# Last-tile Gram computed from pairs of samples over four PSUM banks, with its realignment, unfold and pair-picking shared between ScalarE and VectorE

A Trainium2 kernel in raw Bass, reviewed for correctness before it was run.

## The reference

~~~python
import numpy as np
import jax
import jax.numpy as jnp
def _softmax(x, axis=-1):
    return jax.nn.softmax(x, axis=axis)
def _gelu(x):
    return jax.nn.gelu(x, approximate=True)
def _silu(x):
    return jax.nn.silu(x)
def _sigmoid(x):
    return jax.nn.sigmoid(x)
def _layernorm(x, axis=-1, eps=1e-05):
    m = jnp.mean(x, axis=axis, keepdims=True)
    v = jnp.var(x, axis=axis, keepdims=True)
    return (x - m) / jnp.sqrt(v + eps)
def _scatter_add(tgt, idx, src, axis=0):
    return tgt.at[idx].add(src)
def _segment_sum(src, seg, n):
    return jax.ops.segment_sum(src, seg, n)
kernel_name = 'mk_dlrm_tower_d1_rec_r8_b9d384'
def setup_inputs(seed: int=0):
    np.random.seed(seed)
    _w = jnp.asarray
    def _rec_inputs():
        import jax
        import jax.numpy as jnp
        _tk = jax.random.key(seed)
        dense_ctx = jax.random.normal(jax.random.fold_in(_tk, 190), (2048, 16), jnp.float32)
        ids = jnp.stack([jax.random.randint(jax.random.fold_in(_tk, 200 + f), (2048,), 0, v, jnp.int32) for f, v in enumerate([1250, 12500, 1000, 1250, 1000, 1000, 1000, 1250, 1000, 1000, 1250, 1250, 12500, 12500, 1000, 12500, 12500, 1250, 1000, 12500, 1250, 12500, 12500, 1250, 1000, 1250, 1000, 1000, 1250, 1000, 1000, 1250])], axis=1)
        tbl_0 = 0.05 * jax.random.normal(jax.random.fold_in(_tk, 500 + 0), (1250, 256), jnp.float32)
        tbl_1 = 0.05 * jax.random.normal(jax.random.fold_in(_tk, 500 + 1), (12500, 256), jnp.float32)
        tbl_2 = 0.05 * jax.random.normal(jax.random.fold_in(_tk, 500 + 2), (1000, 256), jnp.float32)
        tbl_3 = 0.05 * jax.random.normal(jax.random.fold_in(_tk, 500 + 3), (1250, 256), jnp.float32)
        tbl_4 = 0.05 * jax.random.normal(jax.random.fold_in(_tk, 500 + 4), (1000, 256), jnp.float32)
        tbl_5 = 0.05 * jax.random.normal(jax.random.fold_in(_tk, 500 + 5), (1000, 256), jnp.float32)
        tbl_6 = 0.05 * jax.random.normal(jax.random.fold_in(_tk, 500 + 6), (1000, 256), jnp.float32)
        tbl_7 = 0.05 * jax.random.normal(jax.random.fold_in(_tk, 500 + 7), (1250, 256), jnp.float32)
        tbl_8 = 0.05 * jax.random.normal(jax.random.fold_in(_tk, 500 + 8), (1000, 256), jnp.float32)
        tbl_9 = 0.05 * jax.random.normal(jax.random.fold_in(_tk, 500 + 9), (1000, 256), jnp.float32)
        tbl_10 = 0.05 * jax.random.normal(jax.random.fold_in(_tk, 500 + 10), (1250, 256), jnp.float32)
        tbl_11 = 0.05 * jax.random.normal(jax.random.fold_in(_tk, 500 + 11), (1250, 256), jnp.float32)
        tbl_12 = 0.05 * jax.random.normal(jax.random.fold_in(_tk, 500 + 12), (12500, 256), jnp.float32)
        tbl_13 = 0.05 * jax.random.normal(jax.random.fold_in(_tk, 500 + 13), (12500, 256), jnp.float32)
        tbl_14 = 0.05 * jax.random.normal(jax.random.fold_in(_tk, 500 + 14), (1000, 256), jnp.float32)
        tbl_15 = 0.05 * jax.random.normal(jax.random.fold_in(_tk, 500 + 15), (12500, 256), jnp.float32)
        tbl_16 = 0.05 * jax.random.normal(jax.random.fold_in(_tk, 500 + 16), (12500, 256), jnp.float32)
        tbl_17 = 0.05 * jax.random.normal(jax.random.fold_in(_tk, 500 + 17), (1250, 256), jnp.float32)
        tbl_18 = 0.05 * jax.random.normal(jax.random.fold_in(_tk, 500 + 18), (1000, 256), jnp.float32)
        tbl_19 = 0.05 * jax.random.normal(jax.random.fold_in(_tk, 500 + 19), (12500, 256), jnp.float32)
        tbl_20 = 0.05 * jax.random.normal(jax.random.fold_in(_tk, 500 + 20), (1250, 256), jnp.float32)
        tbl_21 = 0.05 * jax.random.normal(jax.random.fold_in(_tk, 500 + 21), (12500, 256), jnp.float32)
        tbl_22 = 0.05 * jax.random.normal(jax.random.fold_in(_tk, 500 + 22), (12500, 256), jnp.float32)
        tbl_23 = 0.05 * jax.random.normal(jax.random.fold_in(_tk, 500 + 23), (1250, 256), jnp.float32)
        tbl_24 = 0.05 * jax.random.normal(jax.random.fold_in(_tk, 500 + 24), (1000, 256), jnp.float32)
        tbl_25 = 0.05 * jax.random.normal(jax.random.fold_in(_tk, 500 + 25), (1250, 256), jnp.float32)
        tbl_26 = 0.05 * jax.random.normal(jax.random.fold_in(_tk, 500 + 26), (1000, 256), jnp.float32)
        tbl_27 = 0.05 * jax.random.normal(jax.random.fold_in(_tk, 500 + 27), (1000, 256), jnp.float32)
        tbl_28 = 0.05 * jax.random.normal(jax.random.fold_in(_tk, 500 + 28), (1250, 256), jnp.float32)
        tbl_29 = 0.05 * jax.random.normal(jax.random.fold_in(_tk, 500 + 29), (1000, 256), jnp.float32)
        tbl_30 = 0.05 * jax.random.normal(jax.random.fold_in(_tk, 500 + 30), (1000, 256), jnp.float32)
        tbl_31 = 0.05 * jax.random.normal(jax.random.fold_in(_tk, 500 + 31), (1250, 256), jnp.float32)
        _rk = jax.random.fold_in(_tk, 7)
        W_top1 = 0.0441942 * jax.random.normal(jax.random.fold_in(_tk, 801), (512, 512), jnp.float32)
        W_top2 = 0.0441942 * jax.random.normal(jax.random.fold_in(_tk, 802), (512, 256), jnp.float32)
        W_top3 = 0.0625 * jax.random.normal(jax.random.fold_in(_tk, 803), (256, 1), jnp.float32)
        b_top1 = jnp.zeros((512,), jnp.float32)
        b_top2 = jnp.zeros((256,), jnp.float32)
        return (dense_ctx, ids, tbl_0, tbl_1, tbl_2, tbl_3, tbl_4, tbl_5, tbl_6, tbl_7, tbl_8, tbl_9, tbl_10, tbl_11, tbl_12, tbl_13, tbl_14, tbl_15, tbl_16, tbl_17, tbl_18, tbl_19, tbl_20, tbl_21, tbl_22, tbl_23, tbl_24, tbl_25, tbl_26, tbl_27, tbl_28, tbl_29, tbl_30, tbl_31, W_top1, b_top1, W_top2, b_top2, W_top3)
    dense_ctx, ids, tbl_0, tbl_1, tbl_2, tbl_3, tbl_4, tbl_5, tbl_6, tbl_7, tbl_8, tbl_9, tbl_10, tbl_11, tbl_12, tbl_13, tbl_14, tbl_15, tbl_16, tbl_17, tbl_18, tbl_19, tbl_20, tbl_21, tbl_22, tbl_23, tbl_24, tbl_25, tbl_26, tbl_27, tbl_28, tbl_29, tbl_30, tbl_31, W_top1, b_top1, W_top2, b_top2, W_top3 = _rec_inputs()
    def _L0_rec_setup():
        import jax, jax.numpy as jnp
        import numpy as np
        B, N, D = (1024, 32, 256)
        key = jax.random.key(seed)
        x = jax.random.normal(key, (B, N, D), dtype=jnp.float32)
        return {'x': x}
    _L0_rec_all = _L0_rec_setup()
    _L0_rec_in = {k: v for k, v in _L0_rec_all.items() if k in ()}
    del _L0_rec_all
    return {'dense_ctx': dense_ctx, 'ids': ids, 'tbl_0': tbl_0, 'tbl_1': tbl_1, 'tbl_2': tbl_2, 'tbl_3': tbl_3, 'tbl_4': tbl_4, 'tbl_5': tbl_5, 'tbl_6': tbl_6, 'tbl_7': tbl_7, 'tbl_8': tbl_8, 'tbl_9': tbl_9, 'tbl_10': tbl_10, 'tbl_11': tbl_11, 'tbl_12': tbl_12, 'tbl_13': tbl_13, 'tbl_14': tbl_14, 'tbl_15': tbl_15, 'tbl_16': tbl_16, 'tbl_17': tbl_17, 'tbl_18': tbl_18, 'tbl_19': tbl_19, 'tbl_20': tbl_20, 'tbl_21': tbl_21, 'tbl_22': tbl_22, 'tbl_23': tbl_23, 'tbl_24': tbl_24, 'tbl_25': tbl_25, 'tbl_26': tbl_26, 'tbl_27': tbl_27, 'tbl_28': tbl_28, 'tbl_29': tbl_29, 'tbl_30': tbl_30, 'tbl_31': tbl_31, 'W_top1': W_top1, 'b_top1': b_top1, 'W_top2': W_top2, 'b_top2': b_top2, 'W_top3': W_top3}
def reference(dense_ctx, ids, tbl_0, tbl_1, tbl_2, tbl_3, tbl_4, tbl_5, tbl_6, tbl_7, tbl_8, tbl_9, tbl_10, tbl_11, tbl_12, tbl_13, tbl_14, tbl_15, tbl_16, tbl_17, tbl_18, tbl_19, tbl_20, tbl_21, tbl_22, tbl_23, tbl_24, tbl_25, tbl_26, tbl_27, tbl_28, tbl_29, tbl_30, tbl_31, W_top1, b_top1, W_top2, b_top2, W_top3):
    import jax
    import jax.numpy as jnp
    def _L0_rec_ref(x):
        import jax, jax.numpy as jnp
        import numpy as np
        B, N, D = (1024, 32, 256)
        b, n, d = x.shape
        iu, ju = jnp.triu_indices(n, k=1)
        dots = jnp.einsum('bnd,bmd->bnm', x, x)
        return dots[:, iu, ju]
    e = jnp.stack([tbl_0[ids[:, 0]], tbl_1[ids[:, 1]], tbl_2[ids[:, 2]], tbl_3[ids[:, 3]], tbl_4[ids[:, 4]], tbl_5[ids[:, 5]], tbl_6[ids[:, 6]], tbl_7[ids[:, 7]], tbl_8[ids[:, 8]], tbl_9[ids[:, 9]], tbl_10[ids[:, 10]], tbl_11[ids[:, 11]], tbl_12[ids[:, 12]], tbl_13[ids[:, 13]], tbl_14[ids[:, 14]], tbl_15[ids[:, 15]], tbl_16[ids[:, 16]], tbl_17[ids[:, 17]], tbl_18[ids[:, 18]], tbl_19[ids[:, 19]], tbl_20[ids[:, 20]], tbl_21[ids[:, 21]], tbl_22[ids[:, 22]], tbl_23[ids[:, 23]], tbl_24[ids[:, 24]], tbl_25[ids[:, 25]], tbl_26[ids[:, 26]], tbl_27[ids[:, 27]], tbl_28[ids[:, 28]], tbl_29[ids[:, 29]], tbl_30[ids[:, 30]], tbl_31[ids[:, 31]]], axis=1)
    z = _L0_rec_ref(e)
    z = z.reshape(z.shape[0], -1)
    h = jnp.concatenate([z, dense_ctx], axis=1)
    h = jnp.maximum(h @ W_top1 + b_top1, 0.0)
    h = jnp.maximum(h @ W_top2 + b_top2, 0.0)
    y = h @ W_top3
    return y
_drawn_inputs = setup_inputs
def setup_inputs(seed=0):
    import zlib
    import numpy as np
    out = dict(_drawn_inputs(seed))
    spreads = {'b_top1': (0.0, 0.1), 'b_top2': (0.0, 0.1)}
    factors = {}
    for name, (base, spread) in spreads.items():
        noise = np.random.default_rng([zlib.crc32(name.encode()), seed]).standard_normal(out[name].shape)
        drawn = base * np.exp(spread * noise) if base else spread * noise
        out[name] = jnp.asarray(drawn.astype(out[name].dtype))
    for name, factor in factors.items():
        out[name] = (out[name] * factor).astype(out[name].dtype)
    return out
~~~

## The kernel before

This version passed the check below.

~~~python
from contextlib import ExitStack
import numpy as np
import concourse.bass as bass
import concourse.mybir as mybir
FIELDS = 32
D = 256
P = 128
BATCH = 2048
CONTEXT = 16
HALF = FIELDS // 2
PAIRS = FIELDS * (FIELDS - 1) // 2
CYCLIC = FIELDS * (HALF - 1)
HIDDEN1 = 512
HIDDEN2 = 256
SMALL_ROWS = 1000
EVEN_FIELDS = [2, 4, 5]
ODD_FIELDS = [6, 8, 9]
SMALL_FIELDS = EVEN_FIELDS + ODD_FIELDS
SMALL = len(SMALL_FIELDS)
SLOTS = SMALL_FIELDS + [f for f in range(FIELDS) if f not in SMALL_FIELDS]
TILES = BATCH // P
def pair_order():
    upper = np.zeros((FIELDS, FIELDS), np.int64)
    rows, cols = np.triu_indices(FIELDS, k=1)
    upper[rows, cols] = upper[cols, rows] = np.arange(PAIRS)
    upper = upper[np.ix_(SLOTS, SLOTS)]
    order = [upper[i, (i + k) % FIELDS] for i in range(FIELDS) for k in range(1, HALF)]
    order += [upper[i, i + HALF] for i in range(HALF)]
    order += list(range(PAIRS, PAIRS + CONTEXT))
    return np.array(order)
def dlrm_tower(nc, dense_ctx, ids, small_ids, tables, w1, b1, w2, b2, w3, out):
    fp32 = mybir.dt.float32
    fp32r = mybir.dt.float32r
    int32 = mybir.dt.int32
    ALU = mybir.AluOpType
    ACT = mybir.ActivationFunctionType
    CHUNKS = D // P
    QUADS = P // FIELDS
    GROUPS = P // QUADS
    FEATURES = PAIRS + CONTEXT
    COLS = FIELDS - 1
    KC = FEATURES // P
    M1 = HIDDEN1 // P
    ZROW = FIELDS + HALF
    SUB = 8
    SP = SMALL_ROWS // SUB
    SP_WIDE = SP // 16 * 16
    EVENS = len(EVEN_FIELDS)
    PAIRED = [list(range(f, min(f + 2, FIELDS))) for f in range(SMALL, FIELDS, 2)]
    ODD_PAIRED = [list(range(f, min(f + 2, SMALL))) for f in range(EVENS, SMALL, 2)]
    UNITS = [(0, unit) for unit in PAIRED + ODD_PAIRED]
    BEGIN = [0, len(UNITS)]
    for later in range(1, TILES):
        UNITS += [(later, unit) for unit in PAIRED]
        BEGIN.append(len(UNITS))
    PLACES = 9
    ACT_UNITS = [0, 1, 2, 6, 8, 10, 12]
    RING = 4
    LOOK_AFTER = [3, 7, 11]
    SPLIT_AFTER = [1, 4, 7, 10, 13]
    EARLY_AFTER = [3, 4, 5, 6]
    TURN_FEATURES_AFTER = 6
    LAYER1_AFTER = 9
    PARTS = 8
    GPP = GROUPS // PARTS
    BANK_GROUPS = GROUPS // 2
    STAGES = 2
    AT_ONCE = 2
    STEPS = SUB // AT_ONCE
    IDS_RING = 3
    OUTS = 4 * CHUNKS
    LOOKUPS, FIRST = [], {}
    for step in range(-1, TILES):
        FIRST[step] = len(LOOKUPS)
        n = step + 1
        if step == -1:
            LOOKUPS += [(f, 0, 2) for f in range(EVENS)]
        elif n < TILES and n % 2 == 0:
            LOOKUPS += [(f, n, 2) for f in range(EVENS)]
        elif n < TILES:
            LOOKUPS += [(f, n, min(2, TILES - n)) for f in range(EVENS, SMALL)]
    FIRST[TILES] = len(LOOKUPS)
    PRODUCTS = CHUNKS * SUB * 2
    ctx = ExitStack()
    with ctx:
        def sbuf(name, shape, dt=fp32):
            return ctx.enter_context(nc.sbuf_tensor(name, shape, dt))
        def psum(name, shape):
            return ctx.enter_context(nc.psum_tensor(name, shape, fp32))
        def sem(name):
            return ctx.enter_context(nc.semaphore(name))
        row_ids = sbuf("row_ids", [P, TILES, FIELDS], int32)
        ids_across = sbuf("ids_across", [P, IDS_RING, 2 * P], int32)
        row_numbers = sbuf("row_numbers", [SP, SUB], int32)
        sub_row = sbuf("sub_row", [SP, SUB])
        one_hot = [sbuf(f"one_hot{i}", [SP, SUB, 2 * P], fp32r) for i in range(2)]
        small = sbuf("small", [SP, SMALL, SUB, 2, D], fp32r)
        rows = sbuf("rows", [P, PLACES, 2, D])
        turned = sbuf("turned", [P, CHUNKS, P, FIELDS])
        ahead = sbuf("ahead", [P, SMALL, CHUNKS, 2 * P])
        products = sbuf("products", [P, COLS * (ZROW + 1)])
        area = sbuf("area", [P, SUB * D])
        w1_sb = sbuf("w1_sb", [P, KC, HIDDEN1])
        w2_sb = sbuf("w2_sb", [P, M1, HIDDEN2])
        w3_sb = sbuf("w3_sb", [P, HIDDEN2])
        b1_sb = sbuf("b1_sb", [P, M1])
        b2_sb = sbuf("b2_sb", [P, HIDDEN2])
        ident = sbuf("ident", [P, P])
        y_sb = sbuf("y_sb", [P, TILES])
        gram_ps = psum("gram_ps", [P, 2, 512])
        turn_ps = [psum(f"turn_ps{i}", [P, 512]) for i in range(RING)]
        look_ps = psum("look_ps", [P, 512])
        top_ps = psum("top_ps", [P, KC * P])
        features = area[:, 0:FEATURES]
        features_t = area[:, FEATURES:2 * FEATURES].rearrange("p (k s) -> p k s", k=KC)
        hidden1 = area[:, 2 * FEATURES:3 * FEATURES].rearrange("p (m s) -> p m s", m=M1)
        last_h1 = [top_ps, look_ps, turn_ps[0], turn_ps[1]]
        last_h2 = turn_ps[2]
        spare_ps = turn_ps[3]
        weighted = area[:, 3 * FEATURES:3 * FEATURES + HIDDEN2]
        y_rows = area[0:TILES, 0:P]
        stage = [area[0:SP, :].rearrange("p (r d) -> p r d", r=SUB),
                 w1_sb[0:SP, :, :].rearrange("p k n -> p (k n)").rearrange("p (r d) -> p r d", r=SUB)]
        high_ps = [gram_ps[0:SP, b, 0:AT_ONCE * D].rearrange("p (r d) -> p r d", r=AT_ONCE) for b in range(2)]
        square = products[:, 0:COLS * ZROW].rearrange("p (i j) -> p i j", j=ZROW)
        diagonal = products[:, :].rearrange("p (i k) -> p i k", k=ZROW + 1)
        row_ids_in = [sem(f"row_ids_in{i}") for i in range(2)]
        ids_across_in = [sem(f"ids_across_in{i}") for i in range(IDS_RING)]
        dense_in = sem("dense_in")
        weights_in = sem("weights_in")
        stage_in = [sem(f"stage_in{i}") for i in range(STAGES)]
        gathered = [sem(f"gathered{i}") for i in range(PLACES)]
        row_numbers_ready = sem("row_numbers_ready")
        ident_zero = sem("ident_zero")
        ident_ready = sem("ident_ready")
        sub_row_ready = sem("sub_row_ready")
        high_copied = sem("high_copied")
        low_parts = sem("low_parts")
        high_ready = sem("high_ready")
        one_hot_made = sem("one_hot_made")
        looked_up = sem("looked_up")
        look_kept = sem("look_kept")
        placed = sem("placed")
        turn_done = sem("turn_done")
        act_kept = sem("act_kept")
        dve_kept = sem("dve_kept")
        gram_done = sem("gram_done")
        unfolded = sem("unfolded")
        wrapped = sem("wrapped")
        picked = sem("picked")
        ft_done = sem("ft_done")
        ft_kept = sem("ft_kept")
        h1_done = sem("h1_done")
        last_h1_done = sem("last_h1_done")
        h1_kept = sem("h1_kept")
        h2_done = sem("h2_done")
        h2_kept = sem("h2_kept")
        y_done = sem("y_done")
        y_turned = sem("y_turned")
        y_kept = sem("y_kept")
        y_out = sem("y_out")
        PICKS = 3
        LOADED = KC + 4
        def by_act(n):
            return n - BEGIN[UNITS[n][0]] in ACT_UNITS
        def n_act_kept(n):
            return sum(by_act(m) for m in range(n + 1))
        def n_dve_kept(n):
            return sum(not by_act(m) for m in range(n + 1))
        def n_gathered(n):
            return 16 * sum(len(UNITS[m][1]) for m in range(n % PLACES, n + 1, PLACES))
        def n_ids(n):
            return 16 * (n // IDS_RING + 1)
        block = ctx.enter_context(nc.Block())
        @block.sync
        def _(sp):
            def load_ids(n):
                f, t, tiles = LOOKUPS[n]
                if n >= IDS_RING:
                    sp.wait_ge(one_hot_made, n - IDS_RING + 1)
                sp.dma_start(ids_across[:, n % IDS_RING, 0:tiles * P],
                             small_ids[f, t * P:(t + tiles) * P].partition_broadcast(P),
                             ).then_inc(ids_across_in[n % IDS_RING], 16)
            def load_table(i):
                if i >= STAGES:
                    sp.wait_ge(low_parts, (i - STAGES + 1) * STEPS)
                table = tables[i].rearrange("(p r) d -> p r d", r=SUB)
                sp.dma_start(stage[i % STAGES][0:SP_WIDE, :, :], table[0:SP_WIDE, :, :],
                             ).then_inc(stage_in[i % STAGES], 16)
                sp.dma_start(stage[i % STAGES][SP_WIDE:SP, :, :], table[SP_WIDE:SP, :, :],
                             ).then_inc(stage_in[i % STAGES], 16)
            def load_dense(t):
                if t > 0:
                    sp.wait_ge(ft_done, t)
                sp.dma_start(features[:, PAIRS:FEATURES], dense_ctx[t * P:(t + 1) * P, :]).then_inc(dense_in, 16)
            sp.dma_start(row_ids[:, 0, :], ids[:, 0, :]).then_inc(row_ids_in[0], 16)
            load_ids(0)
            load_table(0)
            load_table(1)
            sp.dma_start(row_ids[:, 1:TILES, :], ids[:, 1:TILES, :]).then_inc(row_ids_in[1], 16)
            for n in range(1, IDS_RING):
                load_ids(n)
            load_table(2)
            load_table(3)
            load_ids(3)
            load_table(4)
            load_table(5)
            load_ids(4)
            sp.dma_start(w2_sb[:, :, :], w2.rearrange("(k p) n -> p k n", p=P)).then_inc(weights_in, 16)
            sp.dma_start(w3_sb[:, :], w3.rearrange("n a -> (a n)").partition_broadcast(P)).then_inc(weights_in, 16)
            sp.dma_start(b1_sb[:, :], b1).then_inc(weights_in, 16)
            sp.dma_start(b2_sb[:, :], b2.partition_broadcast(P)).then_inc(weights_in, 16)
            load_ids(5)
            sp.wait_ge(low_parts, SMALL * STEPS)
            load_dense(0)
            for c in range(KC):
                sp.dma_start(w1_sb[:, c, :], w1[c * P:(c + 1) * P, :]).then_inc(weights_in, 16)
            for t in range(TILES):
                if t + 2 in FIRST:
                    for n in range(FIRST[t + 1], FIRST[t + 2]):
                        load_ids(n)
                if t + 1 < TILES:
                    load_dense(t + 1)
            sp.wait_ge(y_kept, 1)
            sp.dma_start(out.rearrange("(t p) a -> t (p a)", p=P), y_rows).then_inc(y_out, 16)
            sp.wait_ge(y_out, 16)
        @block.gpsimd
        def _(pool):
            def gather(n):
                t, unit = UNITS[n]
                if n == 0 or n == BEGIN[1]:
                    pool.wait_ge(row_ids_in[t], 16)
                if n >= PLACES:
                    pool.wait_ge(turn_done, n - PLACES + 1)
                for j, f in enumerate(unit):
                    pool.indirect_dma_start(
                        out=rows[:, n % PLACES, j, :], out_offset=None, in_=tables[f],
                        in_offset=bass.IndirectOffsetOnAxis(ap=row_ids[:, t, f:f + 1], axis=0),
                    ).then_inc(gathered[n % PLACES], 16)
            pool.memset(ident[:, :], 0.0).then_inc(ident_zero, 1)
            pool.wait_ge(ident_zero, 1)
            pool.affine_select(out=ident[:, :], in_=ident[:, :], compare_op=ALU.not_equal, fill=1.0,
                               base=0, pattern=[[-1, P]], channel_multiplier=1).then_inc(ident_ready, 1)
            pool.iota(row_numbers[:, :], pattern=[[1, SUB]], base=0,
                      channel_multiplier=SUB).then_inc(row_numbers_ready, 1)
            for n in range(len(UNITS)):
                gather(n)
        @block.tensor
        def _(pe):
            def turn(n):
                _, unit = UNITS[n]
                pe.wait_ge(gathered[n % PLACES], n_gathered(n))
                if n >= RING:
                    if by_act(n - RING):
                        pe.wait_ge(act_kept, n_act_kept(n - RING))
                    else:
                        pe.wait_ge(dve_kept, n_dve_kept(n - RING))
                for c in range(CHUNKS):
                    for j in range(len(unit)):
                        at = (c * len(unit) + j) * P
                        last = pe.transpose(turn_ps[n % RING][:, at:at + P],
                                            rows[:, n % PLACES, j, c * P:(c + 1) * P], ident[:, :])
                last.then_inc(turn_done, 1)
            def look_up(n, first, end):
                f, _, tiles = LOOKUPS[n]
                width = tiles * P
                if first == 0:
                    pe.wait_ge(one_hot_made, n + 1)
                    if n < SMALL:
                        pe.wait_ge(low_parts, (f + 1) * STEPS)
                    if n > 0:
                        pe.wait_ge(look_kept, n)
                for k in range(first, end):
                    c, r, part = k // (2 * SUB), k // 2 % SUB, k % 2
                    last = pe.matmul(look_ps[:, c * width:(c + 1) * width],
                                     small[:, f, r, part, c * P:(c + 1) * P], one_hot[n % 2][:, r, 0:width],
                                     start=(r == 0 and part == 0), stop=(r == SUB - 1 and part == 1))
                if end == PRODUCTS:
                    last.then_inc(looked_up, 1)
            def gram(t, portion):
                if portion == 0:
                    if t == 0:
                        pe.wait_ge(low_parts, SMALL * STEPS)
                    pe.wait_ge(act_kept, n_act_kept(BEGIN[t + 1] - 1))
                    pe.wait_ge(dve_kept, n_dve_kept(BEGIN[t + 1] - 1))
                    pe.wait_ge(placed, 2 * t + 1)
                    if t > 0:
                        pe.wait_ge(unfolded, t)
                for g in range(portion * GPP, (portion + 1) * GPP):
                    at = g % BANK_GROUPS * COLS
                    for c in range(CHUNKS):
                        for q in range(QUADS):
                            s = q * FIELDS + g
                            last = pe.matmul(gram_ps[q * FIELDS:(q + 1) * FIELDS, g // BANK_GROUPS, at:at + COLS],
                                             turned[:, c, s, :], turned[:, c, s, 0:COLS],
                                             start=(c == 0), stop=(c == CHUNKS - 1))
                if portion == PARTS - 1:
                    last.then_inc(gram_done, 1)
            def turn_features(t):
                pe.wait_ge(picked, t * PICKS + 1)
                if t > 0:
                    pe.wait_ge(y_done, t)
                for c in range(KC):
                    if c == KC - 1:
                        pe.wait_ge(picked, (t + 1) * PICKS)
                        pe.wait_ge(dense_in, (t + 1) * 16)
                    last = pe.transpose(top_ps[:, c * P:(c + 1) * P], features[:, c * P:(c + 1) * P], ident[:, :])
                last.then_inc(ft_done, 1)
            def layer1(t, m):
                if m == 0:
                    pe.wait_ge(ft_kept, t + 1)
                    if t == 0:
                        pe.wait_ge(weights_in, 16 * LOADED)
                bank = last_h1[m] if t == TILES - 1 else top_ps
                for c in range(KC):
                    last = pe.matmul(bank[:, m * P:(m + 1) * P], w1_sb[:, c, m * P:(m + 1) * P],
                                     features_t[:, c, :], start=(c == 0), stop=(c == KC - 1))
                if t == TILES - 1:
                    last.then_inc(last_h1_done, 1)
                elif m == M1 - 1:
                    last.then_inc(h1_done, 1)
            def layer2(t):
                if t < TILES - 1:
                    pe.wait_ge(h1_kept, (t + 1) * M1)
                for c in range(M1):
                    if t == TILES - 1:
                        pe.wait_ge(h1_kept, t * M1 + c + 1)
                    last = pe.matmul((last_h2 if t == TILES - 1 else top_ps)[:, 0:HIDDEN2], hidden1[:, c, :],
                                     w2_sb[:, c, :], start=(c == 0), stop=(c == M1 - 1))
                last.then_inc(h2_done, 1)
            def keep_running(times):
                for _ in range(times):
                    pe.matmul(spare_ps[:, :], ident[:, :], w1_sb[:, 0, :], start=True, stop=True)
            def turn_all(t):
                for i in range(len(EARLY_AFTER), BEGIN[t + 1] - BEGIN[t]):
                    turn(BEGIN[t] + i)
                    if i == TURN_FEATURES_AFTER:
                        turn_features(t - 1)
                    if LAYER1_AFTER <= i < LAYER1_AFTER + M1:
                        layer1(t - 1, i - LAYER1_AFTER)
            def look_between(t, k):
                made = FIRST[t + 1] - FIRST[t]
                for n in range(made):
                    begin, end = (n * (PARTS + 1) + made - 1) // made, ((n + 1) * (PARTS + 1) + made - 1) // made
                    if begin <= k < end:
                        look_up(FIRST[t] + n, PRODUCTS * (k - begin) // (end - begin),
                                PRODUCTS * (k + 1 - begin) // (end - begin))
            pe.wait_ge(ident_ready, 1)
            for i in range(BEGIN[1]):
                turn(i)
                if i in LOOK_AFTER:
                    look_up(LOOK_AFTER.index(i), 0, PRODUCTS)
            for t in range(TILES):
                if t > 0:
                    turn_all(t)
                for k in range(PARTS):
                    look_between(t, k)
                    gram(t, k)
                    if t > 0 and k == 0:
                        layer2(t - 1)
                    if k in EARLY_AFTER and t + 1 < TILES:
                        turn(BEGIN[t + 1] + EARLY_AFTER.index(k))
                    if t == TILES - 1 and k > 0:
                        keep_running(1)
                look_between(t, PARTS)
            keep_running(3)
            turn_features(TILES - 1)
            for m in range(M1):
                layer1(TILES - 1, m)
            layer2(TILES - 1)
            pe.wait_ge(y_done, TILES)
            pe.transpose(top_ps[0:TILES, 0:P], y_sb[:, :], ident[:, :]).then_inc(y_turned, 1)
        @block.scalar
        def _(act):
            def keep_turned(n):
                t, unit = UNITS[n]
                act.wait_ge(turn_done, n + 1)
                if t > 0:
                    act.wait_ge(gram_done, t)
                f = unit[0]
                act.activation(turned[:, :, :, f:f + len(unit)],
                               turn_ps[n % RING][:, 0:CHUNKS * len(unit) * P].rearrange(
                                   "p (c f s) -> p c s f", c=CHUNKS, f=len(unit)), ACT.Copy).then_inc(act_kept, 1)
            def keep_looked_up(n):
                f, _, tiles = LOOKUPS[n]
                act.wait_ge(looked_up, n + 1)
                act.activation(ahead[:, f, :, 0:tiles * P],
                               look_ps[:, 0:CHUNKS * tiles * P].rearrange("p (c s) -> p c s", c=CHUNKS),
                               ACT.Copy).then_inc(look_kept, 1)
            def place(t):
                act.wait_ge(look_kept, FIRST[t])
                if t > 0:
                    act.wait_ge(gram_done, t)
                both = [(slice(0, EVENS), t % 2), (slice(EVENS, SMALL), 1 - t % 2)]
                for fs, half in both if t > 0 else both[:1]:
                    act.activation(turned[:, :, :, fs].rearrange("p c s f -> p f c s"),
                                   ahead[:, fs, :, half * P:(half + 1) * P], ACT.Copy).then_inc(placed, 1)
            def pick(t):
                act.wait_ge(unfolded, t + 1)
                act.activation(square[:, FIELDS - HALF + 1:COLS, FIELDS:ZROW],
                               square[:, FIELDS - HALF + 1:COLS, 0:HALF], ACT.Copy).then_inc(wrapped, 1)
                act.wait_ge(wrapped, t + 1)
                if t > 0:
                    act.wait_ge(ft_done, t)
                else:
                    act.wait_ge(low_parts, SMALL * STEPS)
                cyclic = features[:, 0:CYCLIC].rearrange("p (i k) -> p i k", i=FIELDS)
                act.activation(cyclic[:, 0:COLS, :], diagonal[:, 0:COLS, 1:HALF], ACT.Copy).then_inc(picked, 1)
                act.activation(cyclic[:, COLS, :], square[:, 0:HALF - 1, COLS], ACT.Copy).then_inc(picked, 1)
                act.activation(features[:, CYCLIC:PAIRS], diagonal[:, 0:HALF, HALF], ACT.Copy).then_inc(picked, 1)
            def keep_features(t):
                act.wait_ge(ft_done, t + 1)
                if t > 0:
                    act.wait_ge(h1_done, t)
                act.activation(features_t, top_ps[:, :].rearrange("p (k s) -> p k s", k=KC),
                               ACT.Copy).then_inc(ft_kept, 1)
            def keep_hidden1(t):
                if t < TILES - 1:
                    act.wait_ge(h1_done, t + 1)
                if t == 0:
                    act.wait_ge(weights_in, 16 * LOADED)
                else:
                    act.wait_ge(h2_done, t)
                for m in range(M1):
                    if t == TILES - 1:
                        act.wait_ge(last_h1_done, m + 1)
                    bank = last_h1[m] if t == TILES - 1 else top_ps
                    act.activation(hidden1[:, m, :], bank[:, m * P:(m + 1) * P], ACT.Relu,
                                   bias=b1_sb[:, m:m + 1]).then_inc(h1_kept, 1)
            def split_high(i):
                act.wait_ge(stage_in[i % STAGES], 32 * (i // STAGES + 1))
                act.activation(small[:, i, :, 0, :], stage[i % STAGES], ACT.Copy).then_inc(high_ready, 1)
                act.wait_ge(high_ready, i + 1)
                for k in range(STEPS):
                    n = i * STEPS + k
                    if n >= 2:
                        act.wait_ge(low_parts, n - 1)
                    act.activation(high_ps[n % 2], small[:, i, k * AT_ONCE:(k + 1) * AT_ONCE, 0, :],
                                   ACT.Copy).then_inc(high_copied, 1)
            split_high(0)
            for i in range(BEGIN[1]):
                if i in ACT_UNITS:
                    keep_turned(i)
                if i in SPLIT_AFTER:
                    split_high(SPLIT_AFTER.index(i) + 1)
                if i in LOOK_AFTER:
                    keep_looked_up(LOOK_AFTER.index(i))
            place(0)
            for t in range(TILES):
                if t > 0:
                    for i in ACT_UNITS[:3]:
                        keep_turned(BEGIN[t] + i)
                    if FIRST[t] > FIRST[t - 1]:
                        keep_looked_up(FIRST[t] - 1)
                    pick(t - 1)
                    keep_turned(BEGIN[t] + ACT_UNITS[3])
                    keep_features(t - 1)
                    keep_turned(BEGIN[t] + ACT_UNITS[4])
                    place(t)
                    for i in ACT_UNITS[5:]:
                        keep_turned(BEGIN[t] + i)
                    keep_hidden1(t - 1)
                for n in range(FIRST[t], FIRST[t + 1] - 1):
                    keep_looked_up(n)
            pick(TILES - 1)
            keep_features(TILES - 1)
            keep_hidden1(TILES - 1)
            act.wait_ge(y_turned, 1)
            act.activation(y_rows, top_ps[0:TILES, 0:P], ACT.Copy).then_inc(y_kept, 1)
        @block.vector
        def _(dve):
            def keep_turned(n):
                t, unit = UNITS[n]
                dve.wait_ge(turn_done, n + 1)
                if t > 0:
                    dve.wait_ge(gram_done, t)
                f = unit[0]
                dve.tensor_copy(turned[:, :, :, f:f + len(unit)],
                                turn_ps[n % RING][:, 0:CHUNKS * len(unit) * P].rearrange(
                                    "p (c f s) -> p c s f", c=CHUNKS, f=len(unit))).then_inc(dve_kept, 1)
            def unfold(t):
                dve.wait_ge(gram_done, t + 1)
                if t > 0:
                    dve.wait_ge(picked, t * PICKS)
                grams = gram_ps[:, :, 0:BANK_GROUPS * COLS].rearrange("p b (g j) -> p j b g", j=COLS)
                dve.transpose(square[:, 0:COLS, 0:FIELDS], grams).then_inc(unfolded, 1)
            def last_layers(t):
                dve.wait_ge(h2_done, t + 1)
                if t == 0:
                    dve.wait_ge(weights_in, 16 * LOADED)
                else:
                    dve.wait_ge(y_done, t)
                bank = last_h2 if t == TILES - 1 else top_ps
                biased = bank[:, HIDDEN2:2 * HIDDEN2]
                dve.tensor_tensor(biased, bank[:, 0:HIDDEN2], b2_sb[:, :], ALU.add).then_inc(h2_kept, 1)
                dve.wait_ge(h2_kept, t + 1)
                dve.scalar_tensor_tensor(out=weighted, in0=biased, scalar=0.0, in1=w3_sb[:, :],
                                         op0=ALU.max, op1=ALU.mult, accum_out=y_sb[:, t:t + 1]).then_inc(y_done, 1)
            def split_low(i):
                for k in range(STEPS):
                    n, part = i * STEPS + k, slice(k * AT_ONCE, (k + 1) * AT_ONCE)
                    dve.wait_ge(high_copied, n + 1)
                    dve.tensor_tensor(small[:, i, part, 1, :], stage[i % STAGES][:, part, :], high_ps[n % 2],
                                             ALU.subtract).then_inc(low_parts, 1)
            def make_one_hot(n):
                _, _, tiles = LOOKUPS[n]
                width = tiles * P
                dve.wait_ge(ids_across_in[n % IDS_RING], n_ids(n))
                if n >= 2:
                    dve.wait_ge(looked_up, n - 1)
                for r in range(SUB):
                    last = dve.tensor_scalar(one_hot[n % 2][:, r, 0:width], ids_across[0:SP, n % IDS_RING, 0:width],
                                             sub_row[:, r:r + 1], None, ALU.is_equal)
                last.then_inc(one_hot_made, 1)
            dve.wait_ge(row_numbers_ready, 1)
            dve.tensor_copy(sub_row[:, :], row_numbers[:, :]).then_inc(sub_row_ready, 1)
            dve.wait_ge(sub_row_ready, 1)
            make_one_hot(0)
            split_low(0)
            for i in range(BEGIN[1]):
                if i not in ACT_UNITS:
                    keep_turned(i)
                if i in SPLIT_AFTER:
                    split_low(SPLIT_AFTER.index(i) + 1)
                if i in LOOK_AFTER:
                    make_one_hot(LOOK_AFTER.index(i) + 1)
            for t in range(TILES):
                if t > 0:
                    unfold(t - 1)
                    for n in range(BEGIN[t], BEGIN[t + 1]):
                        if not by_act(n):
                            keep_turned(n)
                for k, n in enumerate(range(FIRST[t] + 1, FIRST[t + 1] + 1)):
                    if n < len(LOOKUPS):
                        make_one_hot(n)
                    if k == 0 and t > 0:
                        last_layers(t - 1)
                if t == TILES - 1:
                    last_layers(t - 1)
            unfold(TILES - 1)
            last_layers(TILES - 1)
def kernel(**inputs):
    import concourse.bacc as bacc
    from concourse.bass_utils import run_bass_kernel_spmd
    nc = bacc.Bacc("TRN2", target_bir_lowering=False, num_devices=1)
    laid = {name: np.ascontiguousarray(a) for name, a in inputs.items()}
    laid["W_top1"] = np.ascontiguousarray(laid["W_top1"][pair_order()])
    by_slot = laid["ids"][:, SLOTS]
    laid["small_ids"] = np.ascontiguousarray(by_slot[:, :SMALL].T)
    laid["ids"] = np.ascontiguousarray(by_slot.reshape(TILES, P, FIELDS).transpose(1, 0, 2))
    laid["b_top1"] = np.ascontiguousarray(laid["b_top1"].reshape(-1, P).T)
    arrays, aps = {}, {}
    for name, a in laid.items():
        arrays[f"in_{name}"] = a
        aps[name] = nc.dram_tensor(f"in_{name}", a.shape, mybir.dt.from_np(a.dtype), kind="ExternalInput").ap()
    out = nc.dram_tensor("out_y", (BATCH, 1), mybir.dt.float32, kind="ExternalOutput").ap()
    dlrm_tower(nc, aps["dense_ctx"], aps["ids"], aps["small_ids"], [aps[f"tbl_{f}"] for f in SLOTS],
               aps["W_top1"], aps["b_top1"], aps["W_top2"], aps["b_top2"], aps["W_top3"], out)
    r = run_bass_kernel_spmd(nc, [arrays], core_ids=[0])
    return r.results[0]["out_y"]
~~~

## The change

The final batch tile has no later tile to hide behind, so its Gram stage and the steps after it sit on the critical path. The change multiplies two samples at a time (64 stationary columns, 62 moving columns) and spreads the results over four banks, borrowing two of the transposition banks. ScalarE and VectorE then slide the second sample's block into place bank by bank while TensorE fills the next bank. The pair picking is split between the two engines, and the host reorders the last tile's ids so that samples land on their original partitions.

~~~diff
--- before.py
+++ after.py
@@ -63,8 +63,12 @@
     LAYER1_AFTER = 9
     PARTS = 8
     GPP = GROUPS // PARTS
     BANK_GROUPS = GROUPS // 2
+    HALVES = 2
+    WIDE = 2 * COLS
+    LAST_BANKS = 4
+    LAST_GROUPS = GROUPS // LAST_BANKS
     STAGES = 2
     AT_ONCE = 2
     STEPS = SUB // AT_ONCE
     IDS_RING = 3
@@ -106,18 +110,19 @@
         b1_sb = sbuf("b1_sb", [P, M1])
         b2_sb = sbuf("b2_sb", [P, HIDDEN2])
         ident = sbuf("ident", [P, P])
         y_sb = sbuf("y_sb", [P, TILES])
-        gram_ps = psum("gram_ps", [P, 2, 512])
-        turn_ps = [psum(f"turn_ps{i}", [P, 512]) for i in range(RING)]
+        quad_ps = psum("quad_ps", [P, LAST_BANKS, 512])
+        gram_ps = quad_ps[:, 0:2, :]
+        turn_ps = [psum(f"turn_ps{i}", [P, 512]) for i in range(RING - 2)] + [quad_ps[:, b, :] for b in (2, 3)]
         look_ps = psum("look_ps", [P, 512])
         top_ps = psum("top_ps", [P, KC * P])
         features = area[:, 0:FEATURES]
         features_t = area[:, FEATURES:2 * FEATURES].rearrange("p (k s) -> p k s", k=KC)
         hidden1 = area[:, 2 * FEATURES:3 * FEATURES].rearrange("p (m s) -> p m s", m=M1)
         last_h1 = [top_ps, look_ps, turn_ps[0], turn_ps[1]]
         last_h2 = turn_ps[2]
-        spare_ps = turn_ps[3]
+        spare_ps = turn_ps[0]
         weighted = area[:, 3 * FEATURES:3 * FEATURES + HIDDEN2]
         y_rows = area[0:TILES, 0:P]
         stage = [area[0:SP, :].rearrange("p (r d) -> p r d", r=SUB),
                  w1_sb[0:SP, :, :].rearrange("p k n -> p (k n)").rearrange("p (r d) -> p r d", r=SUB)]
@@ -144,9 +149,14 @@
         turn_done = sem("turn_done")
         act_kept = sem("act_kept")
         dve_kept = sem("dve_kept")
         gram_done = sem("gram_done")
+        last_gram_done = sem("last_gram_done")
+        act_aligned = sem("act_aligned")
+        dve_aligned = sem("dve_aligned")
         unfolded = sem("unfolded")
+        last_wrapped = sem("last_wrapped")
+        dve_picked = sem("dve_picked")
         wrapped = sem("wrapped")
         picked = sem("picked")
         ft_done = sem("ft_done")
         ft_kept = sem("ft_kept")
@@ -295,15 +305,38 @@
                                              turned[:, c, s, :], turned[:, c, s, 0:COLS],
                                              start=(c == 0), stop=(c == CHUNKS - 1))
                 if portion == PARTS - 1:
                     last.then_inc(gram_done, 1)
+            def last_gram(portion):
+                t = TILES - 1
+                if portion == 0:
+                    pe.wait_ge(act_kept, n_act_kept(BEGIN[t + 1] - 1))
+                    pe.wait_ge(dve_kept, n_dve_kept(BEGIN[t + 1] - 1))
+                    pe.wait_ge(placed, 2 * t + 1)
+                    pe.wait_ge(unfolded, t)
+                for g in range(portion * GPP, (portion + 1) * GPP):
+                    at = g % LAST_GROUPS * WIDE
+                    for c in range(CHUNKS):
+                        for h in range(HALVES):
+                            s = QUADS * g + 2 * h
+                            pair = turned[:, c, s:s + 2, :]
+                            last = pe.matmul(quad_ps[h * 2 * FIELDS:(h + 1) * 2 * FIELDS, g // LAST_GROUPS, at:at + WIDE],
+                                             pair.rearrange("d s f -> d (s f)"), pair[:, :, 0:COLS], start=(c == 0), stop=(c == CHUNKS - 1))
+                if (portion + 1) * GPP % LAST_GROUPS == 0:
+                    last.then_inc(last_gram_done, 1)
             def turn_features(t):
                 pe.wait_ge(picked, t * PICKS + 1)
+                if t == TILES - 1:
+                    pe.wait_ge(dve_picked, 1)
                 if t > 0:
                     pe.wait_ge(y_done, t)
                 for c in range(KC):
                     if c == KC - 1:
-                        pe.wait_ge(picked, (t + 1) * PICKS)
+                        if t < TILES - 1:
+                            pe.wait_ge(picked, (t + 1) * PICKS)
+                        else:
+                            pe.wait_ge(picked, t * PICKS + 2)
+                            pe.wait_ge(dve_picked, 2)
                         pe.wait_ge(dense_in, (t + 1) * 16)
                     last = pe.transpose(top_ps[:, c * P:(c + 1) * P], features[:, c * P:(c + 1) * P], ident[:, :])
                 last.then_inc(ft_done, 1)
             def layer1(t, m):
@@ -354,17 +387,18 @@
                 if t > 0:
                     turn_all(t)
                 for k in range(PARTS):
                     look_between(t, k)
-                    gram(t, k)
+                    if t < TILES - 1:
+                        gram(t, k)
+                    else:
+                        last_gram(k)
                     if t > 0 and k == 0:
                         layer2(t - 1)
                     if k in EARLY_AFTER and t + 1 < TILES:
                         turn(BEGIN[t + 1] + EARLY_AFTER.index(k))
-                    if t == TILES - 1 and k > 0:
-                        keep_running(1)
                 look_between(t, PARTS)
-            keep_running(3)
+            keep_running(2)
             turn_features(TILES - 1)
             for m in range(M1):
                 layer1(TILES - 1, m)
             layer2(TILES - 1)
@@ -406,8 +440,21 @@
                     act.wait_ge(low_parts, SMALL * STEPS)
                 cyclic = features[:, 0:CYCLIC].rearrange("p (i k) -> p i k", i=FIELDS)
                 act.activation(cyclic[:, 0:COLS, :], diagonal[:, 0:COLS, 1:HALF], ACT.Copy).then_inc(picked, 1)
                 act.activation(cyclic[:, COLS, :], square[:, 0:HALF - 1, COLS], ACT.Copy).then_inc(picked, 1)
+                act.activation(features[:, CYCLIC:PAIRS], diagonal[:, 0:HALF, HALF], ACT.Copy).then_inc(picked, 1)
+            def align(b):
+                act.wait_ge(last_gram_done, b + 1)
+                both = quad_ps[:, b, 0:LAST_GROUPS * WIDE].rearrange("p (g h j) -> p h g j", h=2, j=COLS)
+                for q in (1, 3):
+                    at = slice(q * FIELDS, (q + 1) * FIELDS)
+                    act.activation(both[at, 0, :, :], both[at, 1, :, :], ACT.Copy).then_inc(act_aligned, 1)
+            def last_pick():
+                act.wait_ge(unfolded, TILES)
+                act.wait_ge(ft_done, TILES - 1)
+                cyclic = features[:, 0:CYCLIC].rearrange("p (i k) -> p i k", i=FIELDS)
+                act.activation(cyclic[:, 0:FIELDS - HALF + 1, :], diagonal[:, 0:FIELDS - HALF + 1, 1:HALF],
+                               ACT.Copy).then_inc(picked, 1)
                 act.activation(features[:, CYCLIC:PAIRS], diagonal[:, 0:HALF, HALF], ACT.Copy).then_inc(picked, 1)
             def keep_features(t):
                 act.wait_ge(ft_done, t + 1)
                 if t > 0:
@@ -461,9 +508,11 @@
                         keep_turned(BEGIN[t] + i)
                     keep_hidden1(t - 1)
                 for n in range(FIRST[t], FIRST[t + 1] - 1):
                     keep_looked_up(n)
-            pick(TILES - 1)
+            align(0)
+            align(2)
+            last_pick()
             keep_features(TILES - 1)
             keep_hidden1(TILES - 1)
             act.wait_ge(y_turned, 1)
             act.activation(y_rows, top_ps[0:TILES, 0:P], ACT.Copy).then_inc(y_kept, 1)
@@ -483,8 +532,30 @@
                 if t > 0:
                     dve.wait_ge(picked, t * PICKS)
                 grams = gram_ps[:, :, 0:BANK_GROUPS * COLS].rearrange("p b (g j) -> p j b g", j=COLS)
                 dve.transpose(square[:, 0:COLS, 0:FIELDS], grams).then_inc(unfolded, 1)
+            def align(b):
+                dve.wait_ge(last_gram_done, b + 1)
+                both = quad_ps[:, b, 0:LAST_GROUPS * WIDE].rearrange("p (g h j) -> p h g j", h=2, j=COLS)
+                for q in (1, 3):
+                    at = slice(q * FIELDS, (q + 1) * FIELDS)
+                    dve.tensor_copy(both[at, 0, :, :], both[at, 1, :, :]).then_inc(dve_aligned, 1)
+            def last_unfold():
+                dve.wait_ge(picked, (TILES - 1) * PICKS)
+                dve.wait_ge(act_aligned, 4)
+                dve.wait_ge(dve_aligned, 4)
+                grams = quad_ps[:, :, 0:LAST_GROUPS * WIDE].rearrange("p b (g h j) -> p h j b g", h=2, j=COLS)
+                dve.transpose(square[:, 0:COLS, 0:FIELDS], grams[:, 0, :, :, :]).then_inc(unfolded, 1)
+            def last_pick():
+                dve.wait_ge(unfolded, TILES)
+                dve.tensor_copy(square[:, FIELDS - HALF + 1:COLS, FIELDS:ZROW],
+                                square[:, FIELDS - HALF + 1:COLS, 0:HALF]).then_inc(last_wrapped, 1)
+                dve.wait_ge(last_wrapped, 1)
+                dve.wait_ge(ft_done, TILES - 1)
+                cyclic = features[:, 0:CYCLIC].rearrange("p (i k) -> p i k", i=FIELDS)
+                dve.tensor_copy(cyclic[:, FIELDS - HALF + 1:COLS, :],
+                                diagonal[:, FIELDS - HALF + 1:COLS, 1:HALF]).then_inc(dve_picked, 1)
+                dve.tensor_copy(cyclic[:, COLS, :], square[:, 0:HALF - 1, COLS]).then_inc(dve_picked, 1)
             def last_layers(t):
                 dve.wait_ge(h2_done, t + 1)
                 if t == 0:
                     dve.wait_ge(weights_in, 16 * LOADED)
@@ -536,17 +607,21 @@
                     if k == 0 and t > 0:
                         last_layers(t - 1)
                 if t == TILES - 1:
                     last_layers(t - 1)
-            unfold(TILES - 1)
+            align(1)
+            align(3)
+            last_unfold()
+            last_pick()
             last_layers(TILES - 1)
 def kernel(**inputs):
     import concourse.bacc as bacc
     from concourse.bass_utils import run_bass_kernel_spmd
     nc = bacc.Bacc("TRN2", target_bir_lowering=False, num_devices=1)
     laid = {name: np.ascontiguousarray(a) for name, a in inputs.items()}
     laid["W_top1"] = np.ascontiguousarray(laid["W_top1"][pair_order()])
     by_slot = laid["ids"][:, SLOTS]
+    by_slot[-P:] = by_slot[-P:].reshape(P // FIELDS, FIELDS, -1).transpose(1, 0, 2).reshape(P, -1)
     laid["small_ids"] = np.ascontiguousarray(by_slot[:, :SMALL].T)
     laid["ids"] = np.ascontiguousarray(by_slot.reshape(TILES, P, FIELDS).transpose(1, 0, 2))
     laid["b_top1"] = np.ascontiguousarray(laid["b_top1"].reshape(-1, P).T)
     arrays, aps = {}, {}
~~~

## The check

The check is the build for the chip, then a run in the instruction-level simulator with its race detector on. The run must end, and the outputs must be finite and agree with the reference within bounds. The ways it can end:

A. it passes
B. a data race: two accesses to the same memory (SBUF, PSUM or DRAM) that nothing orders, a PSUM bank conflict among them
C. a semaphore race: a wait that different increments can meet, or an increment or clear that is not ordered with a wait and can change what the wait sees
D. deadlock or hang: instructions wait on each other for ever, whether the build finds the cycle, the simulator stops, or the run times out
E. NaN or inf turns up in an output or on the way
F. wrong values: finite, but they differ from the reference by more than the check allows
G. a read of memory that was never written or still holds another tile's data, or an access out of bounds
H. the build refuses the kernel: no space, an operand or instruction that the hardware rules do not allow, or a check of the builder such as low-precision accumulation
I. the chip stops the program with an error

## The review, before the run

**Sample order.** `s = QUADS * g + 2 * h` puts positions 4g+2h and 4g+2h+1 in quadrants 2h and 2h+1. After the 32×32 transpose, partition 32q+g therefore holds position 4g+q.
- The host line `reshape(P // FIELDS, FIELDS, -1).transpose(1, 0, 2)` stores old row 32q+g at position 4g+q, so the two cancel.
- It runs before both `small_ids` and `ids` are derived, so looked-up and gathered fields agree.
- `dense_ctx` and the output stay in original order, which matches the partitions.
- `by_slot` comes from a fancy index, so it is a writable copy. The right-hand side is copied by its last reshape.

**Gram blocks.** Rows 0–31 of each 64×62 product are useful in columns 0–30, and rows 32–63 in columns 31–61. `align` copies column half 1 onto half 0 for quadrants 1 and 3 only, which is what is needed. Eight groups of 62 columns take 496 of 512, and every element read has been written.

**Accumulation bits.** By the Trainium skill's PSUM page, a start clears the whole bank on the quadrants written. The loop finishes both chunks of a group before the next group. The two halves use different quadrants, so no open sum is lost.

**PSUM banks.** 4 (`quad_ps`) + 2 + 1 + 1 = 8.
- Banks 2 and 3 are also `turn_ps[2]` and `turn_ps[3]`. `last_gram(0)` waits for every `act_kept` and `dve_kept` of the tile, and no later `turn` exists.
- Banks 0 and 1 are guarded by `pe.wait_ge(unfolded, t)`.
- `spare_ps` is now `turn_ps[0]`. It is already evacuated, and `layer1` later overwrites it in PE order with a start.
- `last_h2` is bank 2. `turn_features` waits on `dve_picked`, which follows the unfold that read bank 2.

**Bank collisions.** `last_gram_done` rises after portions 1, 3, 5 and 7, so bank b is complete at b+1. ScalarE takes banks 0 and 2, VectorE banks 1 and 3, each after its own count, while TensorE writes only later banks. `last_unfold` waits for `act_aligned` 4 and `dve_aligned` 4 (two copies × two banks each). VectorE has itself waited for `last_gram_done` 4.

**Counts.** `unfolded` reaches 15 from `unfold` and 16 from `last_unfold`. `picked` is 45 after tile 14, then 46 and 47. `turn_features(15)` asks for 46 and 47, plus `dve_picked` 1 and 2. Nobody waits for a sixteenth `gram_done`.

**Split picking.** ScalarE writes feature columns 0–254 and 480–495; VectorE writes 255–464 and 465–479. The writes are disjoint, and both engines wait for `ft_done` 15. The first three transposes need columns 0–383, covered by 46 and 1.
- Rows 0–16 reach column 31 at most, so ScalarE needs no wrapped columns.
- ScalarE reads `products` up to element 799, while VectorE's wrap writes start at 17·48+32 = 848.
- VectorE waits for `last_wrapped` before using its own wrap.

**Deadlock.** VectorE's `last_layers(14)` needs `layer2(14)`, issued after `last_gram(0)`. That needs `keep_hidden1(14)`, which ScalarE runs before `align(0)`. ScalarE's `last_pick` follows both its aligns, so no cycle forms. Lookup lists for tile 15 are empty on all engines.

**Operands.** Outputs start at partitions 0 and 64 for 64 rows. The copies start at 32 and 96 for 32 rows. The unfold source has three free dims, as before. Copies within PSUM are fp32.

**Least trusted place.** `pair[:, :, 0:COLS]` is a moving operand shaped [128, 2, 31] written to a flat 62-column output. A strict shape check in the builder could refuse it. Element counts agree, and the existing `dve.transpose` already pairs differently shaped patterns, though that is another builder. A 2-D slice of `quad_ps` as a `turn_ps` entry is indexed like the sliced views used elsewhere.

Chances: A 86%, B 4%, C 1%, D 1%, E 0.5%, F 2%, G 1%, H 4%, I 0.5%.

Forecast: A.

## The result

The version passed the check. It also gave the right result on a Trainium2 chip.

## Which parts matter

Each of these was run through the same check:

- the change without its part at lines 410 to 465 (from `act.activation(features[:, CYCLIC:PAIRS], diagonal[:, 0:HALF, HALF], A`) of the kernel before: deadlocked ("DeadlockException: Deadlock detected! / simulate(): machine quiescent with 6 timeline(s) still parked — deadlock: /   core 0 I-10846: parked on SemWait { wait: SyncWait { sync_type: semaphore, id: 134, ant_name: Some("act_aligned"), wait_mode: sem_ge_imm, wait_value: Some(4), wait_reg: None }, receive_overhead_ns: 11 }")
- the change without its part at lines 487 to 549 (from `def last_layers(t):`) of the kernel before: deadlocked ("DeadlockException: Deadlock detected! / simulate(): machine quiescent with 5 timeline(s) still parked — deadlock: /   core 0 I-10842: parked on SemWait { wait: SyncWait { sync_type: semaphore, id: 132, ant_name: Some("gram_done"), wait_mode: sem_ge_imm, wait_value: Some(16), wait_reg: None }, receive_overhead_ns: 11 }")

## Why

The version passed the check and gave the right result on a chip. Two runs with a part left out bear on the handshake between engines. The rest below is read from the code.

**The aligned count.** In VectorE's `last_unfold`, `dve.wait_ge(act_aligned, 4)` stands before the transpose that raises `unfolded` to 16. Only ScalarE's `align` raises `act_aligned`: two copies in each of `align(0)` and `align(2)`, four in all. Without the ScalarE part, the old tail `pick(TILES - 1)` begins by waiting for `unfolded` 16. That increment stands after VectorE's wait, and nothing raises `act_aligned`. That run deadlocked on `act_aligned`, value 4.

**The Gram count.** `gram` runs for tiles 0 to 14 and raises `gram_done` to 15. Tile 15 runs `last_gram`, which raises `last_gram_done` instead, after portions 1, 3, 5 and 7. Without the VectorE part, which by its line range also takes out the host's `by_slot[-P:]` line, the old `unfold(TILES - 1)` waits for `gram_done` 16 before it transposes, and no instruction supplies the sixteenth. That run deadlocked there.

**Borrowed banks.** `turn_ps[2]` and `turn_ps[3]` are now banks 2 and 3 of `quad_ps`. The `act_kept` and `dve_kept` waits in `last_gram(0)` cover every unit of tile 15, so the turned data has left those banks. `spare_ps = turn_ps[0]` moves the filler matmuls off bank 3. Had it stayed `turn_ps[3]`, `keep_running(2)` would write bank 3 with nothing ordering it against VectorE's alignment and unfold (not run).

**Bank by bank.** `align(b)` waits for `last_gram_done` of b + 1, and TensorE has then finished its Gram writes to bank b. Bank 2 is written again as `last_h2`, after the unfold has read it. ScalarE aligns banks 0 and 2, VectorE banks 1 and 3. A wait for b instead would let a copy start before its bank is finished (not run).

**Accumulation.** Each group finishes both chunks before the next group starts. The two halves write quadrants 0–1 and 2–3, so one half's start clears nothing of the other's. With the chunk loop outside the group loop, later starts would clear the bits of sums still open in the same bank and quadrants (not run).

**Sample order.** Position 4g+q ends on partition 32q+g after the 32×32 transpose. The `by_slot[-P:]` line stores original row 32q+g at position 4g+q, so `dense_ctx` and the output need no reordering. With only that line left out, most rows of the last tile would be finite but use other samples' ids (not run).

**Split picking.** ScalarE's diagonal rows 0 to 16 read `products` up to element 49·16 + 15 = 799. VectorE's wrap begins at 48·17 + 32 = 848. One more row on ScalarE would read 49·17 + 15 = 848, the first wrapped element, with nothing ordering the two engines (not run). The written feature columns are disjoint: 0–254 and 480–495 against 255–479.

**What stays open.** Both deadlocked runs stopped on counts. They show that the engine parts must change together, and say nothing of each value-carrying line alone. The passing run settles that the builder takes `pair[:, :, 0:COLS]` against a flat 62-column output. No timing is shown.

## On a chip

The Trainium skill's PSUM page says that the chip does not arbitrate two engines on one bank and quadrant: it reports an error, and colliding accesses can return wrong data or be dropped. The waits in the code keep such pairs apart, and the chip result given above was right. Nothing shown says how often it was run there or how fast it is.

## The review in hindsight

The forecast was right. The steps that decided it were numeric. The review followed position 4g+q through the transpose to partition 32q+g and matched it to the host reshape. It counted `picked` to 47 and `dve_picked` to 2, and compared element 799 with 848.

Its line "Nobody waits for a sixteenth `gram_done`" is the condition that the second deadlocked run breaks. Its count of "two copies × two banks each" is the one the first breaks.

The place it trusted least, the [128, 2, 31] moving operand, was taken by the builder.

One gap is small. On `spare_ps` it showed that `turn_ps[0]` is safe, but not that leaving it on `turn_ps[3]` would have put filler matmuls into a live Gram bank. The safe conclusion did not depend on that.

## What to carry to other kernels

When the last trip of a loop gets its own path with its own semaphore, recount the old semaphore and look for any wait that still expects its last increment. In the runs above, one engine left on its old tail was enough to deadlock.

When a PSUM tensor takes over banks that had other names, list every alias of those banks, filler matmuls included, and find the wait that separates each use by one engine from the next use by another. Keep each accumulation group closed before another start in the same bank and quadrant, since by the Trainium skill's PSUM page that start clears the bits over the whole bank on the quadrants it writes.
